# Row-tiling and splitting the TensorE accumulation of state products into y in the scan phase, with the two parts interleaved with the dB·x matmuls

A Trainium2 kernel in raw Bass, reviewed for correctness before it was run.

## The reference

~~~python
import numpy as np
import jax
import jax.numpy as jnp
def _softmax(x, axis=-1):
    return jax.nn.softmax(x, axis=axis)
def _gelu(x):
    return jax.nn.gelu(x, approximate=True)
def _silu(x):
    return jax.nn.silu(x)
def _sigmoid(x):
    return jax.nn.sigmoid(x)
def _layernorm(x, axis=-1, eps=1e-05):
    m = jnp.mean(x, axis=axis, keepdims=True)
    v = jnp.var(x, axis=axis, keepdims=True)
    return (x - m) / jnp.sqrt(v + eps)
def _scatter_add(tgt, idx, src, axis=0):
    return tgt.at[idx].add(src)
def _segment_sum(src, seg, n):
    return jax.ops.segment_sum(src, seg, n)
kernel_name = 'mk_seq_postln_d1_jaxref_r4_8a79c0'
def setup_inputs(seed: int=0):
    np.random.seed(seed)
    _w = jnp.asarray
    def _L0_attn_setup():
        import jax, jax.numpy as jnp
        import numpy as np
        from functools import partial
        B_, L_, H_, DIN_, K_, N_, R_ = (2, 512, 256, 512, 4, 16, 64)
        def _selective_scan(x, delta, A, Bm, Cm, D):
            dA = jnp.exp(jnp.einsum('bld,dn->bldn', delta, A))
            dBx = jnp.einsum('bld,bln->bldn', delta * x, Bm)
            b, l, d, n = dA.shape
            def step(z, inp):
                dA_t, dBx_t, c_t = inp
                z = dA_t * z + dBx_t
                y = jnp.einsum('bdn,bn->bd', z, c_t)
                return (z, y)
            z0 = jnp.zeros((b, d, n), x.dtype)
            _, ys = jax.lax.scan(step, z0, (jnp.moveaxis(dA, 1, 0), jnp.moveaxis(dBx, 1, 0), jnp.moveaxis(Cm, 1, 0)))
            y = jnp.moveaxis(ys, 0, 1)
            return y + x * D
        key = jax.random.key(seed)
        ks = jax.random.split(key, 9)
        s = lambda f: 1.0 / f ** 0.5
        A = jnp.tile(jnp.arange(1, N_ + 1, dtype=jnp.float32)[None, :], (DIN_, 1))
        return {'hidden_states': jax.random.normal(ks[0], (B_, L_, H_), jnp.float32), 'w_in': jax.random.normal(ks[1], (2 * DIN_, H_), jnp.float32) * s(H_), 'w_conv': jax.random.normal(ks[2], (DIN_, 1, K_), jnp.float32) * s(DIN_), 'w_xproj': jax.random.normal(ks[3], (R_ + 2 * N_, DIN_), jnp.float32) * s(DIN_), 'w_dt': jax.random.normal(ks[4], (DIN_, R_), jnp.float32) * s(R_), 'b_dt': jnp.zeros((DIN_,), jnp.float32), 'A_log': jnp.log(A), 'D': jnp.ones((DIN_,), jnp.float32), 'w_out': jax.random.normal(ks[5], (H_, DIN_), jnp.float32) * s(DIN_)}
    _L0_attn_in = _L0_attn_setup()
    def _L0_ffn_setup():
        import jax, jax.numpy as jnp
        import numpy as np
        NUM_HEADS = 16
        TOP_K = 2
        key = jax.random.key(seed)
        ks = jax.random.split(key, 5)
        B, S, D, E = (4, 512, 256, 8)
        scale = 0.02
        return {'x': jax.random.normal(ks[0], (B, S, D), dtype=jnp.float32), 'W_qkv': jax.random.normal(ks[1], (D, 3 * D), dtype=jnp.float32) * scale, 'b_qkv': jnp.zeros((3 * D,), dtype=jnp.float32), 'W_gate': jax.random.normal(ks[2], (D, E), dtype=jnp.float32) * scale, 'b_gate': jnp.zeros((E,), dtype=jnp.float32), 'W_experts': jax.random.normal(ks[3], (E, D, D), dtype=jnp.float32) * scale, 'b_experts': jnp.zeros((E, D), dtype=jnp.float32)}
    _L0_ffn_in = _L0_ffn_setup()
    _d = {'L0_attn_hidden_states': _L0_attn_in['hidden_states'], 'L0_attn_w_in': _L0_attn_in['w_in'], 'L0_attn_w_conv': _L0_attn_in['w_conv'], 'L0_attn_w_xproj': _L0_attn_in['w_xproj'], 'L0_attn_w_dt': _L0_attn_in['w_dt'], 'L0_attn_b_dt': _L0_attn_in['b_dt'], 'L0_attn_A_log': _L0_attn_in['A_log'], 'L0_attn_D': _L0_attn_in['D'], 'L0_attn_w_out': _L0_attn_in['w_out'], 'L0_ffn_W_qkv': _L0_ffn_in['W_qkv'], 'L0_ffn_b_qkv': _L0_ffn_in['b_qkv'], 'L0_ffn_W_gate': _L0_ffn_in['W_gate'], 'L0_ffn_b_gate': _L0_ffn_in['b_gate'], 'L0_ffn_W_experts': _L0_ffn_in['W_experts'], 'L0_ffn_b_experts': _L0_ffn_in['b_experts']}
    _x0 = _d['L0_attn_hidden_states']
    _d['L0_attn_hidden_states'] = jax.random.normal(jax.random.fold_in(jax.random.key(seed), 1), (8, 1024, 256), dtype=_x0.dtype)
    del _x0
    return _d
def reference(L0_attn_hidden_states, L0_attn_w_in, L0_attn_w_conv, L0_attn_w_xproj, L0_attn_w_dt, L0_attn_b_dt, L0_attn_A_log, L0_attn_D, L0_attn_w_out, L0_ffn_W_qkv, L0_ffn_b_qkv, L0_ffn_W_gate, L0_ffn_b_gate, L0_ffn_W_experts, L0_ffn_b_experts):
    def _L0_attn_ref(hidden_states, w_in, w_conv, w_xproj, w_dt, b_dt, A_log, D, w_out):
        import jax, jax.numpy as jnp
        import numpy as np
        from functools import partial
        B_, L_, H_, DIN_, K_, N_, R_ = (2, 512, 256, 512, 4, 16, 64)
        def _selective_scan(x, delta, A, Bm, Cm, D):
            dA = jnp.exp(jnp.einsum('bld,dn->bldn', delta, A))
            dBx = jnp.einsum('bld,bln->bldn', delta * x, Bm)
            b, l, d, n = dA.shape
            def step(z, inp):
                dA_t, dBx_t, c_t = inp
                z = dA_t * z + dBx_t
                y = jnp.einsum('bdn,bn->bd', z, c_t)
                return (z, y)
            z0 = jnp.zeros((b, d, n), x.dtype)
            _, ys = jax.lax.scan(step, z0, (jnp.moveaxis(dA, 1, 0), jnp.moveaxis(dBx, 1, 0), jnp.moveaxis(Cm, 1, 0)))
            y = jnp.moveaxis(ys, 0, 1)
            return y + x * D
        b, l, h = hidden_states.shape
        d_in, n = A_log.shape
        hs_res = hidden_states @ w_in.T
        hs, res = (hs_res[..., :d_in], hs_res[..., d_in:])
        xc = jnp.moveaxis(hs, 1, 2)
        xc = jax.lax.conv_general_dilated(xc, w_conv, window_strides=(1,), padding=[(K_ - 1, 0)], dimension_numbers=('NCH', 'OIH', 'NCH'), feature_group_count=d_in)
        hs = jax.nn.silu(jnp.moveaxis(xc, 1, 2))
        A = -jnp.exp(A_log)
        x_dbl = hs @ w_xproj.T
        dt, Bm, Cm = (x_dbl[..., :R_], x_dbl[..., R_:R_ + n], x_dbl[..., R_ + n:])
        delta = jax.nn.softplus(dt @ w_dt.T + b_dt)
        y = _selective_scan(hs, delta, A, Bm, Cm, D)
        y = y * jax.nn.silu(res)
        return y @ w_out.T
    def _L0_ffn_ref(x, W_qkv, b_qkv, W_gate, b_gate, W_experts, b_experts):
        import jax, jax.numpy as jnp
        import numpy as np
        NUM_HEADS = 16
        TOP_K = 2
        B, S, D = x.shape
        H = NUM_HEADS
        hd = D // H
        E = W_gate.shape[-1]
        qkv = (x @ W_qkv + b_qkv).reshape(B, S, 3, H, hd)
        q, k, v = (qkv[:, :, 0], qkv[:, :, 1], qkv[:, :, 2])
        attn = jnp.einsum('bqhd,bkhd->bhqk', q, k) / jnp.sqrt(jnp.asarray(hd, x.dtype))
        attn = jax.nn.softmax(attn, axis=-1)
        attn_out = jnp.einsum('bhqk,bkhd->bqhd', attn, v).reshape(B, S, D)
        gate = jax.nn.softmax(x @ W_gate + b_gate, axis=-1)
        top_g, top_i = jax.lax.top_k(gate, TOP_K)
        combine = jnp.sum(jax.nn.one_hot(top_i, E, dtype=x.dtype) * top_g[..., None], axis=2)
        expert_out = jnp.einsum('bsd,edf->bsef', x, W_experts) + b_experts
        moe_out = jnp.einsum('bsef,bse->bsf', expert_out, combine)
        return attn_out + moe_out
    x = L0_attn_hidden_states
    x = _layernorm(x + _L0_attn_ref(x, L0_attn_w_in, L0_attn_w_conv, L0_attn_w_xproj, L0_attn_w_dt, L0_attn_b_dt, L0_attn_A_log, L0_attn_D, L0_attn_w_out), axis=-1)
    x = _layernorm(x + _L0_ffn_ref(x, L0_ffn_W_qkv, L0_ffn_b_qkv, L0_ffn_W_gate, L0_ffn_b_gate, L0_ffn_W_experts, L0_ffn_b_experts), axis=-1)
    return x
_drawn_inputs = setup_inputs
def setup_inputs(seed=0):
    import zlib
    import numpy as np
    out = dict(_drawn_inputs(seed))
    spreads = {'L0_attn_b_dt': (0.0, 2.0),
     'L0_attn_D': (1.0, 0.6),
     'L0_ffn_b_qkv': (0.0, 0.1),
     'L0_ffn_b_gate': (0.0, 0.1),
     'L0_ffn_b_experts': (0.0, 0.329)}
    factors = {'L0_attn_w_xproj': 8.0,
     'L0_attn_w_dt': 8.0,
     'L0_attn_A_log': 28.819,
     'L0_ffn_W_qkv': 5.679}
    for name, (base, spread) in spreads.items():
        noise = np.random.default_rng([zlib.crc32(name.encode()), seed]).standard_normal(out[name].shape)
        drawn = base * np.exp(spread * noise) if base else spread * noise
        out[name] = jnp.asarray(drawn.astype(out[name].dtype))
    for name, factor in factors.items():
        out[name] = (out[name] * factor).astype(out[name].dtype)
    return out
~~~

## The kernel before

This version passed the check below.

Parts that the change does not touch are left out, as marked.

~~~python
from contextlib import ExitStack
import concourse.bass as bass
from concourse import mybir
F32 = mybir.dt.float32
BF16 = mybir.dt.bfloat16
F32R = mybir.dt.float32r
F16 = mybir.dt.float16
ALU = mybir.AluOpType
ACT = mybir.ActivationFunctionType
AX = mybir.AxisListType
P = 128
NB = 8
T = 1024
TT = T // P
H = 256
KH = H // P
DIN = 512
M = DIN // P
NS = 16
R = 64
KC = 4
PAD = KC - 1
HALF = 512
HEADS = 16
HD = H // HEADS
E = 8
QR = 3 * HD
QPART = (0, 0, 1)
KPART = (0, 1, 0)
QM = QR + 2
RG = 64
CH = 4
HC = HEADS // CH
SEQ = (0, 2, 1, 3)
X_UP = 2.0 ** 3
QW_UP = 2.0 ** 12
W_UP = 2.0 ** 14
Q_UP = 2.0 ** 15
XD = R + 2 * NS
QD = 64
QS = 2
QN = 2
NG = NS // QS
CR = 4
GR = M * NG
NI = 8
TB = 64
ZR = 8
AR = 4
SZ = 4
CZ = 9
VC = 32
EPS = 1e-5
# ... lines 54 to 67 left out
def mamba_phase(nc, d):
    with ExitStack() as ctx:
        def sb(name, shape, dt=F32):
            return ctx.enter_context(nc.sbuf_tensor(name, shape, dt))
        def sem(name):
            return ctx.enter_context(nc.semaphore(name))
        ps = ctx.enter_context(nc.psum_tensor("ps1", [P, 8, HALF], F32))
# ... lines 75 to 81 left out
        d_col = sb("d_col", [P, M])
        a_rep = sb("a_rep", [P, M, QN, NG])
        ident = sb("ident1", [P, P])
        eye = sb("eye", [P, TB])
        d_diag = sb("d_diag", [P, M, P])
        one_col = sb("one_col1", [P, 1])
# ... lines 88 to 102 left out
        dA = sb("dA", [P, AR, T])
        z = sb("z", [P, ZR, T])
        stats = sb("stats1", [P, TT, 6])
        ln = sb("ln1", [P, 3, TT])
# ... lines 107 to 157 left out
        s_z = sem("z_ready")
        s_zc = sem("zC_ready")
        s_y = sem("zC_added")
        s_yg = sem("y_gated")
        s_o = sem("out_proj_done")
        s_r = sem("residual_added")
# ... lines 164 to 171 left out
        U = M * NG * QN
        CONSTS = 5 + M
        WEIGHTS = 16 * (3 + 2 + 1 + QS * QN + 1 + M)
        RAW = 2
        X_ORDER = (0, 2, 3, 1)
        LAST_OUT = (6, 7, 2, 3, 4, 5, 0, 1)
        Y, IN, XP = 0, 1, 3
        POOL_M = 1
        @block.sync
        def _(sp):
# ... lines 182 to 189 left out
            def load_rep(b, m):
                sp.wait_ge(s_dl, b * M + (m + 1))
                sp.wait_ge(s_da, max(b * U + (m - 1) * 16, 0) + AR)
                for j in range(QN):
                    slot = m % 2 * QN + j
                    for q in range(QS):
                        sp.dma_start(rep[q * QD:(q + 1) * QD, slot, :], delta[j * QD:(j + 1) * QD, :]).then_inc(s_rep[slot], 16)
            def load_c(b, first, last):
                for n in range(first, last):
                    g = n % NG
                    sp.wait_ge(s_zc, b * U + (n * QN + CZ - (CR - 1) * QN))
                    for q in range(QS):
                        sp.dma_start(c_rep[q * QD:(q + 1) * QD, n % CR, :],
                                     d["c"][b:b + 1, g * QS + q, :].broadcast_to([QD, T])).then_inc(s_cr[n % CR], 16)
            def load_w_hs():
                sp.dma_start(w_hs, d["w_in"][:, 0:DIN].rearrange("(k p) n -> p k n", p=P)).then_inc(s_wh, 16)
# ... lines 206 to 215 left out
            def units(b, more):
# ... lines 217 to 227 left out
                if more:
                    load_x_turned(b + 1)
                else:
                    sp.wait_ge(s_st, (b + 1) * 16)
                    load_x(b)
# ... lines 233 to 239 left out
                if more:
                    sp.wait_ge(s_ir, (b + 1) * M)
                    sp.dma_start(xT[:, :, :], d["xT"][b + 1:b + 2].rearrange("o (k p) t -> p (o k) t", p=P)).then_inc(s_xt, 16)
                load_c(b, 31, GR)
                if more:
                    first_c(b + 1)
# ... lines 246 to 251 left out
            for r in range(2):
                sp.dma_start(eye[r * TB:(r + 1) * TB, :], d["ident"][0:TB, 0:TB]).then_inc(s_w, 16)
            sp.dma_start(ident[:, :], d["ident"]).then_inc(s_w, 16)
            for q in range(QS):
                for j in range(QN):
                    sp.dma_start(a_raw[q * QD:(q + 1) * QD, j, :, :], d["a_log"][j * QD:(j + 1) * QD, :, :]).then_inc(s_w, 16)
            sp.wait_ge(s_const, 3)
            sp.dma_start(w_dt[0:R, :], d["w_dt"]).then_inc(s_w, 16)
            for m in range(M):
                sp.dma_start(w_dt[XD:XD + 1, m * P:(m + 1) * P], d["b_dt"][:, m:m + 1].rearrange("p o -> o p"),
                             allow_slow_non_contiguous=True).then_inc(s_w, 16)
            load_x(0)
            load_w_out(0)
# ... lines 265 to 270 left out
        def _(pool):
            pool.sem_inc(s_zc, CZ)
            pool.memset(one_col[:, :], 1.0).then_inc(s_const, 1)
            pool.memset(eps_col[:, :], EPS).then_inc(s_const, 1)
# ... lines 275 to 283 left out
            def first_conv():
# ... lines 285 to 287 left out
                for j in range(KC):
                    tap = tap_t if j else hs[:, m, :]
                    weight = w_conv[:, m, PAD - j:PAD - j + 1].broadcast_to([P, T - j])
                    mult = pool.tensor_tensor(tap[:, 0:T - j], h_raw[:, 0:T - j], weight, ALU.mult)
                    if j:
                        mult.then_inc(s_cvp, 1)
                        pool.wait_ge(s_cvp, 2 * j - 1)
                        pool.tensor_tensor(hs[:, m, j:T], hs[:, m, j:T], tap[:, 0:T - j], ALU.add).then_inc(s_cvp if j < KC - 1 else s_cvpd, 1)
                        if j < KC - 1:
                            pool.wait_ge(s_cvp, 2 * j)
            def units(b):
                for k in range(U):
# ... lines 300 to 302 left out
                    if k % QN == 0:
                        pool.wait_ge(s_cr[slot], b * (GR // CR * QS * 16) + (k // QN // CR + 1) * (QS * 16))
                    pool.tensor_tensor(z[:, k % ZR, :], z[:, k % ZR, :], c_rep[:, slot, :], ALU.mult).then_inc(s_zc, 1)
            first_conv()
            for b in range(NB):
                units(b)
        @block.tensor
        def _(pe):
            pe.sem_inc(s_y, ZR // QN)
            pe.sem_inc(s_dbx, 1)
            def in_proj(w, src, col, bank, half, then):
                for k in range(KH):
                    mm = pe.matmul(ps[:, bank + half, :], w[:, k, col * P:(col + 1) * P],
                                   src[:, k, half * HALF:(half + 1) * HALF], start=(k == 0), stop=(k == KH - 1))
                if half == 1:
                    mm.then_inc(then, 1)
            def dt_half(m, bank, half):
                return pe.matmul(ps[:, bank + half, :], w_dt[:, m * P:(m + 1) * P],
                                 x_dbl[:, half * HALF:(half + 1) * HALF], start=True, stop=True)
            def dt_proj(m):
                dt_half(m, 6, 0)
                dt_half(m, 6, 1).then_inc(s_dt, 1)
            def turn_u(b, m, to):
                pe.wait_ge(s_u, b * M + (m + 1))
                for i in range(NI):
                    mm = pe.transpose(ps[:, 2 * to + i // 4, (i % 4) * P:(i % 4 + 1) * P], sp_w[:, i * P:(i + 1) * P], ident[:, :])
                mm.then_inc(s_tr, 1)
            def turn_b(bank):
                rows = slice(R, R + NS)
                for i in range(NI):
                    for r in range(2):
                        t = r * HALF + i * TB
                        mm = pe.matmul(ps[r * TB:(r + 1) * TB, bank, i * NS:(i + 1) * NS], x_dbl[rows, t:t + TB],
                                       ident[rows, rows], start=True, stop=True)
                mm.then_inc(s_bt, 1)
            def dbx(b, k):
                m, g, j = k // 16, k // QN % NG, k % QN
                if k % 16 == 0:
                    pe.wait_ge(s_ut, b * M + (m + 1))
                if k in (0, 4, 8, 12):
                    pe.wait_ge(s_dg, b * 4 + (k // 4 + 1))
                pe.wait_ge(s_z, b * U + (k + SZ - 1))
                pe.sem_inc(s_free, 1)
                for i in range(NI):
                    for q in range(QS):
                        for r in range(2):
                            rows = slice(r * TB, (r + 1) * TB)
                            mm = pe.matmul(ps[q * QD:(q + 1) * QD, 2 + 2 * (k % 2) + r, i * TB:(i + 1) * TB],
                                           u_t[rows, i, m * P + j * QD:m * P + (j + 1) * QD],
                                           diag[rows, i, g * QS + q, :], start=True, stop=True)
                mm.then_inc(s_dbx, 1)
            def d_times_hs(m):
                for half in range(2):
                    pe.matmul(ps[:, half, :], d_diag[:, m, :], hs[:, m, half * HALF:(half + 1) * HALF],
                              start=True, stop=False, skip_group_check=True)
            def add(b, grp):
                m, g = grp // NG, grp % NG
                if g == 0:
                    pe.wait_ge(s_yg, b * M + (m + 1))
                    d_times_hs(m)
                pe.wait_ge(s_zc, b * U + (grp * QN + QN + CZ))
                for half in range(2):
                    for j in range(QN):
                        mm = pe.matmul(ps[j * QD:(j + 1) * QD, half, :], eye[:, :],
                                       z[:, (grp * QN + j) % ZR, half * HALF:(half + 1) * HALF],
                                       start=False, stop=(g == NG - 1), skip_group_check=True)
                mm.then_inc(s_y, 1)
            def out_proj(b, t):
                a = t // 2
                if t % 2 == 0:
                    if a >= 2:
                        pe.wait_ge(s_r, b * 4 + (a - 1))
                for m in range(M):
                    mm = pe.matmul(ps[:, 6 + a % 2, (t % 2) * H:(t % 2 + 1) * H],
                                   yg[:, m, t * P:(t + 1) * P], w_out[:, m, :], start=(m == 0), stop=(m == M - 1))
                if t % 2:
                    mm.then_inc(s_o, 1)
            def last_out(t, first, last):
                for m in range(first, last):
                    mm = pe.matmul(ps[:, LAST_OUT[t], 0:H],
                                   yg[:, m, t * P:(t + 1) * P], w_out[:, m, :], start=(m == 0), stop=(m == M - 1), skip_group_check=True)
                if last == M and t % 2:
                    mm.then_inc(s_o, 1)
            def x_proj(c, n, m):
                pe.wait_ge(s_hs, c * M + (n + 1))
                for half in range(2):
                    mm = pe.matmul(ps[0:XD, 6 + half, :], w_xp[:, m, :], hs[:, m, half * HALF:(half + 1) * HALF],
                                   start=(n == 0), stop=(n == M - 1))
                if n == M - 1:
                    mm.then_inc(s_xp, 1)
            def prologue():
                pe.wait_ge(s_xt, 16)
                pe.wait_ge(s_wh, 16)
                for m, bank in enumerate((6, 2, 4, 0)):
                    for half in range(2):
                        in_proj(w_hs, xT, m, bank, half, s_ih)
                pe.wait_ge(s_w, WEIGHTS)
                for n, m in enumerate(X_ORDER):
                    x_proj(0, n, m)
                pe.wait_ge(s_xd, 1)
                dt_half(0, 2, 0)
                dt_half(0, 2, 1).then_inc(s_dt, 1)
                turn_b(4)
                turn_u(0, 0, Y)
            def res_proj(b, m, half):
                in_proj(w_res, xT, m, 6, half, s_ir)
            def units(b, more):
                c = b + 1
                for k in range(U):
                    late = (b * U + k) // QN - 3
                    if k % QN == 0 and late >= 0 and late % NG:
                        add(late // GR, late % GR)
                    dbx(b, k)
                    if k % QN == 0 and late >= 0 and late % NG == 0:
                        add(late // GR, late % GR)
                    if k == 2:
                        dt_proj(1)
                    if k == 8:
                        turn_u(b, 1, XP)
                    if k == 10:
                        pe.wait_ge(s_ut, b * M + 2)
                        pe.wait_ge(s_wo, (b + 1) * 16)
                        out_proj(b, 0)
                    if k == 11:
                        out_proj(b, 1)
                    if k == 12:
                        out_proj(b, 2)
                    if k == 14:
                        out_proj(b, 3)
                        out_proj(b, 4)
                    if k == 15:
                        out_proj(b, 5)
                    if k == 16:
                        out_proj(b, 6)
                        out_proj(b, 7)
                    if k == 18:
                        pe.wait_ge(s_xt, (b + 1) * 16)
                        pe.wait_ge(s_r, b * 4 + 3)
                        res_proj(b, 0, 0)
                    if k == 19:
                        pe.wait_ge(s_r, b * 4 + 4)
                        res_proj(b, 0, 1)
                    if k == 20:
                        pe.wait_ge(s_sr, b * M + 1)
                        dt_proj(2)
                    if k == 24:
                        pe.wait_ge(s_spc, (b * M + 2) * 2 + 2)
                        res_proj(b, 1, 0)
                    if k == 26:
                        res_proj(b, 1, 1)
                    if k == 28:
                        pe.wait_ge(s_sr, b * M + 2)
                        turn_u(b, 2, XP)
                    if k == 30:
                        pe.wait_ge(s_ut, b * M + 3)
                        res_proj(b, 2, 0)
                    if k == 34:
                        res_proj(b, 2, 1)
                    if k == 36:
                        pe.wait_ge(s_sr, b * M + 3)
# ... lines 463 to 494 left out
                    if k == 56 and more:
                        x_proj(c, 1, 1)
                    if k == 56 and not more:
                        pe.wait_ge(s_sr, NB * M)
                        pe.wait_ge(s_yg, NB * M)
                    if k in (56, 57) and not more:
                        last_out(k - 56, 0, M - 1)
                    if k == 58 and more:
# ... lines 503 to 514 left out
            for b in range(NB):
                units(b, b < NB - 1)
            add(NB - 1, GR - 3)
            add(NB - 1, GR - 2)
            pe.wait_ge(s_z, NB * U + SZ)
            last_out(2, 0, M - 1)
            last_out(3, 0, M - 1)
            add(NB - 1, GR - 1)
            last_out(4, 0, M - 1)
            last_out(5, 0, M - 1)
            pe.wait_ge(s_yg, NB * M + 1)
            for t in range(TT):
                last_out(t, M - 1 if t < 6 else 0, M)
        @block.scalar
        def _(act):
            act.wait_ge(s_w, WEIGHTS)
            for q in range(QS):
                rows = slice(q * QD, (q + 1) * QD)
                for m in range(M):
                    act.activation(a_rep[rows, m, :, :], a_raw[rows, :, m, :].rearrange("p j (g q) -> p j g q", q=QS)[:, :, :, q],
                                   ACT.Exp).then_inc(s_a, 1)
            act.sem_inc(s_da, AR)
            act.wait_ge(s_const, CONSTS)
            act.wait_ge(s_a, QS * M)
            act.activation(a_rep[:, :, :, :], a_rep[:, :, :, :], ACT.Copy, scale=-1.0).then_inc(s_a, 1)
            act.wait_ge(s_a, QS * M + 1)
            def softplus(b, m):
                at = b * M + (m + 1)
                if m == 0 and b:
                    act.wait_ge(s_hs, (b + 1) * M)
                act.wait_ge(s_dt, at)
                act.activation(sp_e[:, :], pair(XP if at > 1 else IN), ACT.Abs).then_inc(s_abs, 1)
                act.wait_ge(s_abs, at)
                act.activation(sp_e[:, :], sp_e[:, :], ACT.Exp, scale=-1.0).then_inc(s_exp, 1)
                act.wait_ge(s_exp, at)
                act.activation(sp_w[:, :], sp_e[:, :], ACT.Identity, bias=one_col[:, :]).then_inc(s_one, 1)
            def softplus_log(b, m):
# ... lines 552 to 554 left out
                if last >= 0:
                    for j in range(QN):
                        act.wait_ge(s_rep[last % 2 * QN + j], (last // 2 + 1) * (QS * 16))
                act.activation(delta[:, :], sp_w[:, :], ACT.Ln).then_inc(s_ln, 1)
            def take_u(b, m):
                act.wait_ge(s_tr, b * M + (m + 1))
                act.activation(u_t[:, :, m * P:(m + 1) * P], pair(XP if b * M + m else Y).rearrange("p (i c) -> p i c", c=P),
                               ACT.Copy).then_inc(s_ut, 1)
            def take_b(c, bank):
# ... lines 564 to 571 left out
            def first_silu(n):
                m = X_ORDER[n]
                if m == POOL_M:
                    act.wait_ge(s_cvpd, 1)
                else:
                    act.wait_ge(s_cvd, n + 1)
                act.activation(hs[:, m, :], hs[:, m, :], ACT.Silu).then_inc(s_hs, 1)
            def take_raw(c, m):
# ... lines 580 to 584 left out
                if m == M - 1:
                    for j in range(QN):
                        act.wait_ge(s_rep[QN + j], c * (2 * QS * 16))
                act.activation(raw[m % 2], pair(XP), ACT.Copy).then_inc(s_he, 1)
                act.activation(delta[:, :] if m == M - 1 else hs[:, m, :], pair(XP), ACT.Copy,
                               scale=w_conv[:, m, PAD:PAD + 1]).then_inc(s_he, 1)
            def hs_silu(c, m):
                act.wait_ge(s_kd, (c - 1) * M + (m + 1))
                if m == M - 1:
                    act.wait_ge(s_y, (c - 1) * GR + (M - 1) * NG + 1 + ZR // QN)
                act.activation(hs[:, m, :], delta[:, :] if m == M - 1 else hs[:, m, :], ACT.Silu).then_inc(s_hs, 1)
            def log_var(b):
                act.wait_ge(s_ve, b + 1)
# ... lines 598 to 619 left out
            def units(b, more):
                c = b + 1
                for k in range(U):
                    m, g, j = k // 16, k // QN % NG, k % QN
                    i = b * U + k
                    slot = m % 2 * QN + j
                    if g == 0:
                        act.wait_ge(s_rep[slot], b * (2 * QS * 16) + (m // 2 + 1) * (QS * 16))
                    act.wait_ge(s_z, i + (SZ + 1 - AR))
                    act.activation(dA[:, k % AR, :], rep[:, slot, :], ACT.Exp, scale=a_rep[:, m, j, g:g + 1]).then_inc(s_da, 1)
# ... lines 630 to 693 left out
        def _(dve):
            dve.sem_inc(s_z, SZ)
            dve.sem_inc(s_yg, 1)
            dve.wait_ge(s_wc, 16)
            def first_conv(n):
# ... lines 699 to 702 left out
                for back in range(1, KC):
                    dve.wait_ge(s_cv, n * (KC - 1) + back)
                    dve.scalar_tensor_tensor(out=hs[:, m, back:T], in0=src[:, 0:T - back], scalar=w_conv[:, m, PAD - back:PAD - back + 1],
                                             in1=hs[:, m, back:T], op0=ALU.mult, op1=ALU.add)\
                       .then_inc(s_cv if back < KC - 1 else s_cvd, 1)
            def conv(c, m, back):
                to = delta[:, :] if m == M - 1 else hs[:, m, :]
                at = ((c - 1) * M + m) * (KC - 2)
                if back == 1:
                    dve.wait_ge(s_he, RAW * ((c - 1) * M + (m + 1)))
                else:
                    dve.wait_ge(s_kv, at + (back - 1))
                dve.scalar_tensor_tensor(out=to[:, back:T], in0=raw[m % 2][:, 0:T - back], scalar=w_conv[:, m, PAD - back:PAD - back + 1],
                                         in1=to[:, back:T], op0=ALU.mult, op1=ALU.add).then_inc(s_kv if back < KC - 1 else s_kd, 1)
            def log_error(b, m):
                dve.wait_ge(s_one, b * M + (m + 1))
                dve.scalar_tensor_tensor(out=sp_e[:, :], in0=sp_w[:, :], scalar=-1.0, in1=sp_e[:, :],
                                         op0=ALU.add, op1=ALU.subtract).then_inc(s_spc, 1)
            def relu_less_error(b, m):
                at = b * M + m
                dve.wait_ge(s_spc, at * 2 + 1)
                dve.scalar_tensor_tensor(out=sp_e[:, :], in0=pair(XP if at else IN), scalar=0.0, in1=sp_e[:, :],
                                         op0=ALU.max, op1=ALU.subtract).then_inc(s_spc, 1)
            def make_delta(b, m):
# ... lines 727 to 733 left out
            def residual(b, a):
# ... lines 735 to 737 left out
                if b < NB:
                    of = ps[:, 6 + a % 2, :].rearrange("p (t h) -> p t h", t=2)
                else:
                    of = ps[:, LAST_OUT[2 * a]:LAST_OUT[2 * a] + 2, 0:H]
                dve.tensor_tensor(to, to, of, ALU.add).then_inc(s_r, 1)
# ... lines 743 to 749 left out
            def gate(b, m):
                dve.wait_ge(s_y, b * GR + ((m + 1) * NG + ZR // QN))
                dve.wait_ge(s_sr, b * M + (m + 1))
                dve.tensor_tensor(yg[:, m, :], s_res[:, m, :], pair(Y), ALU.mult).then_inc(s_yg, 1)
            def make_diag(c, part):
                dve.wait_ge(s_bc, c + 1)
                first, last = part * 4, (part + 1) * 4
                turned = b_t[:, :].rearrange("p (i n) -> p i n", n=NS)
                dve.tensor_tensor(diag[:, :, first:last, :],
                                  eye[:, :].unsqueeze(1).unsqueeze(1).broadcast_to([P, NI, 4, TB]),
                                  turned[:, :, first:last].unsqueeze(3).broadcast_to([P, NI, 4, TB]), ALU.mult).then_inc(s_dg, 1)
            def units(b, more):
                c = b + 1
                for k in range(U):
                    i = b * U + k
                    if k % QN == 0:
                        dve.wait_ge(s_y, b * GR + (k // QN + 1))
                    dve.wait_ge(s_dbx, i + 2)
                    dve.wait_ge(s_da, i + (AR + 1))
                    dve.tensor_tensor_scan(z[:, k % ZR, :], dA[:, k % AR, :], pair(1 + k % 2), 0.0,
                                           ALU.mult, ALU.add).then_inc(s_z, 1)
                    if k == 3 and b:
# ... lines 772 to 847 left out
            make_u(0, 0)
            for part in range(4):
                make_diag(0, part)
            for b in range(NB):
                units(b, b < NB - 1)
# ... lines 853 to 857 left out
def attention_phase(nc, d):
    with ExitStack() as ctx:
        def sb(name, shape, dt=F32):
            return ctx.enter_context(nc.sbuf_tensor(name, shape, dt))
        def sem(name):
            return ctx.enter_context(nc.semaphore(name))
        ps = ctx.enter_context(nc.psum_tensor("ps2", [P, 8, HALF], F32))
        def pair(i):
            return ps[:, 2 * i:2 * i + 2, :].rearrange("p a b -> p (a b)")
        GV = H + E
        QUARTERS = P // VC
# ... lines 869 to 989 left out
        s_yc = sem("out_tile_centred")
        s_y = sem("out_tile_done")
        s_done = sem("out_stored")
        WEIGHTS = 16 * 7
        CONSTS = 3
        PRE = 2
        LAG = 4
        EU = TT * E // 2
        EARLY = (13, 15, 18, 20, 22, 24, 26, 28)
        LAST = EU - 2
        EBANK = tuple((u + 4) % 8 if u < 8 else 4 + u % 3 if u < LAST else 6 for u in range(EU))
        EPREV = tuple(max((v for v in range(u) if EBANK[v] == EBANK[u]), default=None) for u in range(EU))
        TERMS = tuple((k, w, x) for k in range(KH) for w, x in ((0, 0), (0, 1), (1, 0)))
        RING = (4, 5, 7)
        USERS = []
        for h in range(HEADS):
            for kt in range(TT):
                USERS += [("probs", h, 2 * kt), ("probs", h, 2 * kt + 1)]
                if kt == 3 and h < HEADS - 1:
                    USERS.append(("rows", h + 1, 0))
                if kt == 5 and h:
                    USERS.append(("sums", h - 1, 0))
        SLOT = {user: n for n, user in enumerate(USERS)}
        def ring_bank(user):
            return RING[SLOT[user] % 3] if user in SLOT else 7
        block = ctx.enter_context(nc.Block())
        @block.sync
        def _(sp):
# ... lines 1018 to 1042 left out
            def load_stacks(b, c):
                for j in range(3):
                    for g in range(2):
                        for stack, part, first in ((q_st, QPART[j], 0), (k_st, KPART[j], H)):
                            row = first + c * HC * HD
                            sp.dma_start(stack[g * RG + j * HD:g * RG + (j + 1) * HD, c * HC:(c + 1) * HC, :],
                                         d["qk"][part, row:row + HC * HD, :].rearrange("(h r) t -> r h t", r=HD)
                                         ).then_inc(s_stk[min(c, 1)], 16)
            def max_rows(b, h):
                sp.wait_ge(s_mr, b * HEADS + h + 2)
                for part in range(2):
                    for half in range(2):
                        row = half * RG + QR + part
                        sp.dma_start(q_st[row:row + 1, ds(h, 1), half * HALF:(half + 1) * HALF].rearrange("p o (c q) -> p (o c) q", q=P),
                                     m_rows[part * TT + half * 4:part * TT + half * 4 + 4, :]).then_inc(s_md, 16)
            def store_out(b):
                sp.wait_ge(s_y, (b + 1) * TT)
                sp.dma_start(d["out"][ds(b, 1)].rearrange("o (t p) h -> p (o t) h", p=P), att[:, :, :]).then_inc(s_done, 16)
            sp.wait_ge(s_const, CONSTS)
# ... lines 1062 to 1133 left out
        def _(pe):
            pe.wait_ge(s_wq, 16 * 3)
            def head(stack, half, rows, h, first, n):
                return stack[half * RG:half * RG + rows, h, first:first + n]
            def scores(b, h, qt, half):
                g = b * HEADS + h
                if half == 1:
                    pe.wait_ge(s_mx, g * TT + (qt + 1))
                mm = pe.matmul(ps[:, 2 * (qt % 2) + half, :], head(q_st, half, QR, h, qt * P, P),
                               head(k_st, half, QR, h, half * HALF, HALF), start=True, stop=True)
                if half == 0:
                    mm.then_inc(s_sc, 1)
            def ring_free(b, user):
# ... lines 1147 to 1151 left out
                elif n == -1:
                    pe.wait_ge(s_mr, b * HEADS + 2)
                else:
                    kind, h, i = USERS[n]
                    if kind == "probs":
                        pe.wait_ge(s_p, (b * HEADS + h) * (2 * TT) + i + 3)
                    elif kind == "rows":
                        pe.wait_ge(s_mr, b * HEADS + h + 2)
                    else:
                        pe.wait_ge(s_nm, b * HEADS + h + 2)
            def turn_max(b, h):
                if h:
                    ring_free(b, ("rows", h, 0))
                else:
                    pe.wait_ge(s_nm, b * HEADS + 1)
                pe.wait_ge(s_mp, (b * HEADS + h + 1) * 2)
                pe.transpose(ps[0:2 * TT, ring_bank(("rows", h, 0)), 0:P], m_parts[:, :, :].rearrange("p c t -> p (c t)"), ident[:, :]).then_inc(s_mt, 1)
            def scores_t(b, h, kt, half):
                g = b * HEADS + h
# ... lines 1171 to 1173 left out
                pe.matmul(ps[:, ring_bank(("probs", h, 2 * kt + half)), :], head(k_st, half, QM, h, kt * P, P),
                          head(q_st, half, QM, h, half * HALF, HALF), start=True, stop=True).then_inc(s_st, 1)
            def weigh_v(b, h, kt):
                g = b * HEADS + h
# ... lines 1178 to 1185 left out
                for j in range(QUARTERS):
                    mm = pe.matmul(ps[VC * j:VC * (j + 1), 6, 0:n], v_h[:, kt, :], probs[:, kt, j * n:(j + 1) * n],
                                   start=(kt == 0), stop=(kt == TT - 1), skip_group_check=True)
                mm.then_inc(s_pv, 1)
            def turn_o(b, h):
# ... lines 1191 to 1193 left out
                if h < HEADS - 1:
                    ring_free(b, user)
                else:
                    pe.wait_ge(s_nm, g + 1)
                    pe.wait_ge(s_p, (g + 1) * (2 * TT) + 2)
# ... lines 1199 to 1208 left out
            def qk_proj(b, n, half):
# ... lines 1210 to 1214 left out
                for i, (k, w, x) in enumerate(TERMS):
                    mm = pe.matmul(ps[:, 2 * (n % 2) + half, :], w_qk[:, w, k, mt * P:(mt + 1) * P],
                                   x1T[:, x, k, half * HALF:(half + 1) * HALF], start=(i == 0), stop=(i == len(TERMS) - 1))
                if half == 1:
                    mm.then_inc(s_qk, 1)
            def v_proj(b, t):
                if t < 4:
                    pe.wait_ge(s_parts, b * (2 * KH) + (3 + t // 2))
                else:
                    pe.wait_ge(s_ve, b * TT + (t - 3))
                for i, (k, w, x) in enumerate(TERMS):
# ... lines 1226 to 1247 left out
            def heads(b, more):
                pe.wait_ge(s_stk[1], (b + 1) * (12 * 3 * 16))
                if b == 0:
                    pe.wait_ge(s_k1, 2 * 16)
                step(b, 0, False, True, {})
                for h in range(1, HEADS - PRE):
                    step(b, h, True, True, {})
                step(b, HEADS - 2, True, False, {} if not more else
                     {0: [(turn_x, (0,))], 1: [(turn_x, (1,))], 3: [(qk_proj, (0, 0))], 4: [(qk_proj, (0, 1))],
                      5: [(qk_proj, (1, 0))], 6: [(qk_proj, (1, 1))]})
                step(b, HEADS - 1, True, False, {} if not more else
                     {0: [(qk_proj, (2, 0))], 1: [(qk_proj, (2, 1))], 2: [(qk_proj, (3, 0))], 3: [(qk_proj, (3, 1))]})
                for kt in range(TT - LAG, TT):
# ... lines 1261 to 1265 left out
            def used(b, u):
                pe.wait_ge(s_ec if u % 2 else s_ea, b * (EU // 2) + (u // 2 + 1))
            def expert(b, u):
                t, e2 = u // (E // 2), u % (E // 2)
                if EPREV[u] is not None:
                    used(b, EPREV[u])
                for i, (k, w, x) in enumerate(TERMS):
# ... lines 1273 to 1319 left out
            for k in range(KH):
                pe.matmul(ps[:, 4, 0:2 * HEADS], ones[:, :], sum_qk[:, k, :], start=(k == 0), stop=(k == KH - 1))
            pe.matmul(ps[:, 5, :], ones[:, :], diag_b[:, :, :].rearrange("p m n -> p (m n)"), start=True, stop=True).then_inc(s_qsum, 1)
            for k in range(KH):
                turn_x(0, k)
# ... lines 1325 to 1347 left out
        def _(act):
# ... lines 1349 to 1381 left out
            def take_max(b, h):
                g = b * HEADS + h
                act.wait_ge(s_mt, g + 1)
                act.wait_ge(s_md, g * 64 + 16)
                act.activation(m_rows[:, :], ps[0:2 * TT, ring_bank(("rows", h, 0)), 0:P], ACT.Copy).then_inc(s_mr, 1)
            def scale_expert(b, u):
                i = u // 2
# ... lines 1389 to 1415 left out
            def ln_out(b, first, last):
# ... lines 1417 to 1419 left out
                for t in range(first, last):
                    act.wait_ge(s_yc, b * TT + (t + 1))
                    act.activation(att[:, t, :], att[:, t, :], ACT.Copy, scale=rstd[:, t:t + 1]).then_inc(s_y, 1)
            def experts(b, late):
                act.wait_ge(s_gl, b + 1)
                act.activation(gate[:, :, :], gate[:, :, :], ACT.Exp).then_inc(s_ge, 1)
# ... lines 1426 to 1445 left out
        def _(dve):
# ... lines 1447 to 1464 left out
            def take_max(b, h, qt):
                if qt == 0 and b * HEADS + h >= 2:
                    dve.wait_ge(s_ms, (b * HEADS + h - 2) * 2 + 2)
                dve.wait_ge(s_sc, (b * HEADS + h) * TT + (qt + 1))
                dve.tensor_reduce(neg_max[:, h % 2, qt:qt + 1], pair(qt % 2), AX.X, ALU.max, negate=True).then_inc(s_mx, 1)
            def normalise(b, h):
                g = b * HEADS + h
# ... lines 1472 to 1536 left out
            def join(b, t):
# ... lines 1538 to 1541 left out
                dve.tensor_tensor(acc[:, t, :], acc[:, t, :], x_in[:, t, :], ALU.add).then_inc(s_fa, 1)
            def experts(b, late):
                for t in range(4, TT):
                    take_v(b, t)
# ... lines 1546 to 1576 left out
                for t in range(TT):
                    if late is not None and t < 4:
                        add_experts(late, 2 * t, 2 * t + 2)
                    for e2 in range(E // 2):
# ... lines 1581 to 1583 left out
                        if e2 % 2 == 0:
# ... lines 1585 to 1587 left out
                            if e2 == 0:
                                if late is not None:
                                    dve.wait_ge(s_at, late * 4 + (t // 2 + 1))
                                dve.wait_ge(s_cbs, b + 1)
                                dve.tensor_scalar(acc[:, t, :], bank[:, 0:H], comb_s[:, t, 0:1], None, ALU.mult).then_inc(s_es, 1)
# ... lines 1593 to 1706 left out
def build(nc, d):
    d["c"] = nc.dram_tensor("c_scratch", (NB, NS, T), F32, kind="Internal").ap()
    d["qk"] = nc.dram_tensor("qk_halves", (2, 2 * KH * P, T), F16, kind="Internal").ap()
    d["x1"] = nc.dram_tensor("x1_rows", (NB + 1, T, H), F32, kind="Internal").ap()
    mamba_phase(nc, d)
    attention_phase(nc, d)
def kernel(**inputs):
# ... lines 1714 to 1741 left out
    for name, v in arrays.items():
        v = np.ascontiguousarray(v)
        maps["in_" + name] = v
        d[name] = nc.dram_tensor("in_" + name, v.shape, mybir.dt.from_np(v.dtype), kind="ExternalInput").ap()
    d["out"] = nc.dram_tensor("out", (NB, T, H), F32, kind="ExternalOutput").ap()
    d["x1"] = nc.dram_tensor("x1_scratch", (NB, T, H), F32, kind="Internal").ap()
    d["qk"] = nc.dram_tensor("qk_scratch", (3, 2 * KH * P, T), BF16, kind="Internal").ap()
# ... lines 1749 to 1752 left out
~~~

## The change

The sum of z·C over states into PSUM banks 0 and 1 is recast from full-height matmuls into 64×64 tiles, the same shape that `dbx` uses. Each group is cut into two parts. In a part, the lower partition half feeds one bank and the upper half feeds the other, and the second part swaps the banks. One `dbx` is placed between the parts, so that TensorE delivers the next scan input sooner, and `s_y` is still raised once per group.

~~~diff
--- before.py
+++ after.py
@@ -366,8 +366,23 @@
                         mm = pe.matmul(ps[j * QD:(j + 1) * QD, half, :], eye[:, :],
                                        z[:, (grp * QN + j) % ZR, half * HALF:(half + 1) * HALF],
                                        start=False, stop=(g == NG - 1), skip_group_check=True)
                 mm.then_inc(s_y, 1)
+            def add_part(b, grp, part):
+                m, g = grp // NG, grp % NG
+                if part == 0:
+                    if g == 0:
+                        pe.wait_ge(s_yg, b * M + (m + 1))
+                        d_times_hs(m)
+                    pe.wait_ge(s_zc, b * U + (grp * QN + QN + CZ))
+                for q in range(QS):
+                    rows, half = slice(q * QD, (q + 1) * QD), (q + part) % 2
+                    for j in range(QN):
+                        mm = pe.matmul(ps[j * QD:(j + 1) * QD, half, :], eye[rows, :],
+                                       z[rows, (grp * QN + j) % ZR, half * HALF:(half + 1) * HALF],
+                                       start=False, stop=(g == NG - 1), skip_group_check=True)
+                if part == 1:
+                    mm.then_inc(s_y, 1)
             def out_proj(b, t):
                 a = t // 2
                 if t % 2 == 0:
                     if a >= 2:
@@ -409,13 +424,16 @@
             def units(b, more):
                 c = b + 1
                 for k in range(U):
                     late = (b * U + k) // QN - 3
-                    if k % QN == 0 and late >= 0 and late % NG:
-                        add(late // GR, late % GR)
+                    first = late >= 0 and late % NG == 0
+                    if k % QN == 0 and late >= 0 and not first:
+                        add_part(late // GR, late % GR, 0)
                     dbx(b, k)
-                    if k % QN == 0 and late >= 0 and late % NG == 0:
-                        add(late // GR, late % GR)
+                    if k % QN == 0 and first:
+                        add_part(late // GR, late % GR, 0)
+                    if late >= 0 and k % QN == (1 if first else 0):
+                        add_part(late // GR, late % GR, 1)
                     if k == 2:
                         dt_proj(1)
                     if k == 8:
                         turn_u(b, 1, XP)
~~~

## The check

The check is the build for the chip, then a run in the instruction-level simulator with its race detector on. The run must end, and the outputs must be finite and agree with the reference within bounds. The ways it can end:

A. it passes
B. a data race: two accesses to the same memory (SBUF, PSUM or DRAM) that nothing orders, a PSUM bank conflict among them
C. a semaphore race: a wait that different increments can meet, or an increment or clear that is not ordered with a wait and can change what the wait sees
D. deadlock or hang: instructions wait on each other for ever, whether the build finds the cycle, the simulator stops, or the run times out
E. NaN or inf turns up in an output or on the way
F. wrong values: finite, but they differ from the reference by more than the check allows
G. a read of memory that was never written or still holds another tile's data, or an access out of bounds
H. the build refuses the kernel: no space, an operand or instruction that the hardware rules do not allow, or a check of the builder such as low-precision accumulation
I. the chip stops the program with an error

## The review, before the run

**Arithmetic.** The old `add` contracts 128 rows against `eye`, which is two stacked 64×64 identities, so output row d receives z[d] + z[64+d]. The new `half = (q + part) % 2` gives (q0, bank 0) and (q1, bank 1) in part 0, then (q0, bank 1) and (q1, bank 0) in part 1. With both `j`, every old product is issued exactly once. `eye[rows, :]` and `z[rows, ...]` start on the same partition, and the output starts at `j * QD`. `dbx` already uses this 64×64 placement.

**PSUM bits.** `d_times_hs` starts both banks over all 512 columns and 128 partitions, before part 0 of g = 0. Everything later uses `start=False`. The `dbx` between the parts writes only banks 2 to 5, so its `start=True` clears nothing in banks 0 or 1. In group 7 each region now sees `stop=True` twice. The Trainium skill's PSUM page says that the last flag has no effect on the bits, and `skip_group_check=True` is set.

**Trip count.** `late` is equal for k even and k odd.
- Other groups: both parts run at even k, around `dbx(b, k)`.
- g = 0: part 0 runs at k = 6, 22, 38, 54 and part 1 at k = 7, 23, 39, 55.
- Negative `late` is excluded in all three conditions.
- The last `late` is NB·32 − 4, and the three closing `add` calls take the rest.

Each group raises `s_y` once, so thresholds keep their meaning.

**z ring.** Scan group G waits for `s_y` ≥ G + 1 with 4 preset, so group G − 4 must be added. The increment sits on the last matmul of part 1, and TensorE completes matmuls in order, so part 0's reads are covered. Pool's in-place product is covered by the `s_zc` wait in part 0, which part 1 follows.

**Deadlock.** Completion of a group now also needs one more `dbx`.
- Ordinary group at k: `dbx(k)` needs scans up to k − 2, which need adds only through an older group.
- g = 0: part 1 follows `dbx(k+1)`, which needs scans up to k − 1. Scan k + 2 is the first to need this group.
- `gate(b, m)` waits for group 7 of m, finished at k = 20, 36, 52, or k = 4 of the next batch. It must now follow scan 18, 34, 50 or 2 on VectorE. The visible `if k == 3 and b:` after the scan fits a gate for the old batch, though its body is omitted.
- `hs_silu(c, 3)` waits for group 24, now finished after `dbx(55)`, which needs scan 53 and so dA(53). A call in ScalarE's unit 52 or earlier would lock. `x_proj(c, 1, 1)` stands at k = 56, so `hs_silu(c, 3)` should come well after unit 53.
- TensorE has no extra work at k = 38 or 54, so no wait there can depend on the new increment.

**Gate and PSUM reuse.** VectorE reads `pair(Y)` after the last part 1. The next `d_times_hs` waits on `s_yg`. `hs[:, 3, :]` is rewritten only after an `s_y` that follows its read. These are safe.

**Least trust.** The skill's PSUM page warns that different row tiles must not write one bank and quadrant at the same time. Inside a part the banks differ, and usually a `dbx` stands between parts. After g = 0 it does not. Part 1 at k = 7 ends with q = 1 into bank 0, and k = 8 opens with part 0 of g = 1, q = 0 into bank 0. Only an `s_zc` wait lies between, and it is likely already met. The same adjacency falls at 23/24, and perhaps at 39/40 and 55/56. On silicon this could collide. A detector that orders accesses by program order within an engine would accept it, since matmuls complete in order.

**Numerics.** The sum is still fp32 and is only re-associated.

Chances: A 0.74, B 0.10, C 0.01, D 0.06, E 0.01, F 0.03, G 0.01, H 0.03, I 0.01.

Forecast: A

## The result

The version failed with a data race.

~~~text
PsumBankConflict: PSUM bank conflict (core 0): PE WRITE(ps1) and the earlier PE WRITE(ps1) both use PSUM bank 1, partitions 0-31, and nothing orders them: the earlier instruction is PE instruction #281 and engine PE is only synchronized with PE instructions through #244. PSUM collision: two Tensor Engine matmuls from different row tiles (stationary operands at SBUF partitions 64 and 0, tiling mode 64x64) write the same PSUM bank quadrant (partitions 0-63 and 0-63) without ordering. The PE array runs different row tiles of one tiling mode concurrently; on trn2 this is NRT error 1004 (PSUM_COLLISION) at 4 or more fp32 columns per matmul and silently wrong sums at 1-2 columns. Order the two with a semaphore wait, or put them on different banks. (neuron-cc's scheduler fences such pairs, in a pass concourse does not run; Tile serializes the accesses to each PSUM bank.)
Prior Instruction I-2764 :  PE Matmult out=[dt.float32@ps1_set+512:[[4096, 64], [1, 512]]] in=[dt.float32@z_set+524800:[[8192, 64], [1, 512]], dt.float32@eye_set+4096:[[64, 64], [1, 64]]] start_tensor_calc=False stop_tensor_calc=False tile_size=(64, 64) tile_position=(64, 0) 
Current Instruction I-2800 :  PE Matmult out=[dt.float32@ps1_set+512:[[4096, 64], [1, 512]]] in=[dt.float32@z_set+512:[[8192, 64], [1, 512]], dt.float32@eye_set:[[64, 64], [1, 64]]] start_tensor_calc=False stop_tensor_calc=False tile_size=(64, 64) tile_position=(0, 0) 
~~~

## The repair

A later version passed the same check. Against the failing version:

~~~diff
--- before.py
+++ after.py
@@ -152,18 +152,19 @@
         s_rep = tuple(sem(f"delta_rep_loaded{j}") for j in range(2 * QN))
         s_da = sem("dA_ready")
         s_dbx = sem("dBx_ready")
         s_free = sem("dBx_pair_free")
         s_dls = sem("delta_seen")
         s_free_c = sem("c_rep_slot_free")
         s_z = sem("z_ready")
         s_zc = sem("zC_ready")
         s_y = sem("zC_added")
+        s_half = sem("zC_first_part_added")
         s_yg = sem("y_gated")
         s_o = sem("out_proj_done")
         s_r = sem("residual_added")
         s_lns = sem("ln1_step")
         s_ve = sem("mean_var_done")
         s_lv = sem("log_var_done")
         s_rs = sem("rstd_done")
         s_xc = sem("x1_centred")
         s_x1 = sem("x1_done")
@@ -368,26 +369,29 @@
                                        start=False, stop=(g == NG - 1), skip_group_check=True)
                 mm.then_inc(s_y, 1)
             def add_part(b, grp, part):
                 m, g = grp // NG, grp % NG
                 if part == 0:
                     if g == 0:
                         pe.wait_ge(s_yg, b * M + (m + 1))
                         d_times_hs(m)
                     pe.wait_ge(s_zc, b * U + (grp * QN + QN + CZ))
+                    if g:
+                        pe.wait_ge(s_y, b * GR + grp + ZR // QN)
+                else:
+                    pe.wait_ge(s_half, b * GR + grp + 1)
                 for q in range(QS):
                     rows, half = slice(q * QD, (q + 1) * QD), (q + part) % 2
                     for j in range(QN):
                         mm = pe.matmul(ps[j * QD:(j + 1) * QD, half, :], eye[rows, :],
                                        z[rows, (grp * QN + j) % ZR, half * HALF:(half + 1) * HALF],
                                        start=False, stop=(g == NG - 1), skip_group_check=True)
-                if part == 1:
-                    mm.then_inc(s_y, 1)
+                mm.then_inc(s_y if part else s_half, 1)
             def out_proj(b, t):
                 a = t // 2
                 if t % 2 == 0:
                     if a >= 2:
                         pe.wait_ge(s_r, b * 4 + (a - 1))
                 for m in range(M):
                     mm = pe.matmul(ps[:, 6 + a % 2, (t % 2) * H:(t % 2 + 1) * H],
                                    yg[:, m, t * P:(t + 1) * P], w_out[:, m, :], start=(m == 0), stop=(m == M - 1))
                 if t % 2:
~~~

## Which parts matter

Each of these was run through the same check:

- only the part of the repair at lines 161 to 161 (from `s_yg = sem("y_gated")`) of the failing version: failed with a data race, as before
- the repair without its part at lines 377 to 377 (from `for q in range(QS):`) of the failing version: failed with a data race, as before
- the repair without its part at lines 383 to 384 (from `if part == 1:`) of the failing version: deadlocked ("DeadlockException: Deadlock detected! / simulate(): machine quiescent with 29 timeline(s) still parked — deadlock: /   core 0 I-114: parked on SemWait { wait: SyncWait { sync_type: semaphore, id: 151, ant_name: Some("zC_ready"), wait_mode: sem_ge_imm, wait_value: Some(19), wait_reg: None }, receive_overhead_ns: 0 }")

## Why

**The fault.** The old `add` used `eye[:, :]` and `z[:, ...]`, so each matmul spanned all 128 rows and only one row tile existed. `add_part` cuts the contraction with `rows = slice(q * QD, (q + 1) * QD)`, which makes two row tiles, at partitions 0 and 64. It then picks the bank with `half = (q + part) % 2`.

Inside one part the two tiles use different banks. Across parts they swap, so each bank is written by one row tile and then by the other. The output partitions `ps[j * QD:(j + 1) * QD, half, :]` are the same both times. No semaphore wait in the printed code orders part 1 after part 0, or, for g > 0, a group's part 0 after the previous group's part 1.

**The reported pair.**
- The prior instruction reads `z_set+524800`. The row stride is 8192 and 64 × 8192 = 524288, which leaves 512. That is partition 64, ring slot 0, half 1, so q = 1, part 0, j = 0, into bank 1.
- The current one reads `z_set+512`. That is partition 0, slot 0, half 1, so q = 0, part 1, j = 0, also into bank 1.

**The trip.** Count PE matmuls only.
- The prologue issues 16 + 8 + 2 + 16 + 8 = 50.
- `dbx(0..5)` adds 192 and `dt_proj(1)` adds 2, so `dbx(5)` ends at #244.
- `dbx(6)` reaches #276, `d_times_hs` takes #277 and #278, q = 0 takes #279 and #280, and q = 1, j = 0 is #281.

So this is batch 0, group 0: part 0 at k = 6 and part 1 at k = 7. The gap from I-2764 to I-2800 agrees: one more matmul, then the wait, the `sem_inc` and the 32 matmuls of `dbx(7)`.

**Why `dbx(7)` does not order them.** It waits for `s_z` ≥ 7 + 3 = 10. With 4 preset, that is the sixth scan, i = 5. That scan waited for `s_dbx` ≥ 7, which with 1 preset means `dbx(5)` is done. TensorE is therefore known to be synchronised only through #244, as the message says.

`dbx` does not conflict with itself in this way, because its bank, `2 + 2 * (k % 2) + r`, follows the row tile `r`.

**The repair.** `mm.then_inc(s_y if part else s_half, 1)` signals completion of part 0, and `pe.wait_ge(s_half, b * GR + grp + 1)` holds part 1 for it. For g > 0, `pe.wait_ge(s_y, b * GR + grp + ZR // QN)` holds part 0 until the previous group is added, since s_y is preset to 4. A g = 0 group needs no such wait. Its `s_yg` wait follows a gate that itself waited for the previous `s_y`, and the very first group has no earlier add.

This is a cure: the two row tiles are now ordered by completion. The increments sit on the last matmul of each part, and matmuls complete in order.

**What the runs decide.** The `sem` declaration alone still races. Without the inserted waits the race returns. Without the changed increment, `s_half` stays at 0. Part 1 of group 0 comes after its own part 0 in PE order, but part 0 no longer raises anything, so that wait can never be met.

The printed waiter, on `zC_ready` for 19, fits a consequence. With `s_y` stuck at 4, VectorE stops before scan 8, so Pool can raise `s_zc` only to 9 + 8 = 17. `load_c` needs 19 for n = 8. PE's own parked line is not printed, and Pool's wait on each scan is in lines left out, so this chain is worked out from the rest of the code.

**Not settled.** Both waits lie in one removed part, so no run separates the `s_half` wait from the `s_y` wait. The checker stopped at its first pair. The conflicts between groups follow from the code but were not shown on their own.

## On a chip

Harm is possible: the Trainium skill's PSUM page reports that two matmuls from different row tiles of one tiling mode into one bank and quadrant raise error 1004 at four or more fp32 columns, and these write 512. The reported pair has the 32 matmuls of `dbx(7)` between it and might not overlap, while part 1 at k = 7 and part 0 at k = 8 have no `dbx` between them. No chip run is shown.

## The review in hindsight

The review named the cause, but chose A and gave B only 0.10. It quoted the row-tile rule, then closed it with "A detector that orders accesses by program order within an engine would accept it, since matmuls complete in order." How the checker orders matmuls was assumed. The rule it had just cited concerns two writes of the same engine, so same-engine program order could not be the answer.

It also wrote "usually a `dbx` stands between parts" as though that separated them. The reported pair is exactly such a case. Working out the `s_z` wait in `dbx(7)` would have shown that it proves only `dbx(5)` complete. Setting `(q + part) % 2` beside `2 + 2 * (k % 2) + r` would have shown that `dbx` ties the bank to the row tile and `add_part` does not.

The arithmetic, the trip counts and the z ring were traced soundly.

## What to carry to other kernels

When a full-height matmul is cut into row tiles, list for each PSUM bank and quadrant which row tile writes it in every step, across parts and across groups. If two row tiles of one tiling mode write the same PSUM bank and quadrant, even at different columns, TensorE needs between them a wait, direct or through a chain of waits, that proves the earlier one complete, or an explicit drain; program order on TensorE and unrelated matmuls in between are not enough. For each wait in between, work out which TensorE instruction it actually proves complete. A mapping that ties the bank to the row tile removes this conflict between those matmuls; other writers and readers of the same banks still have to be checked.
